# A change to a kernel

A Trainium2 kernel in raw Bass. Each change is traced through the code before it is run; then its result is given, and at the end why.

## The inputs

From the reference program:

~~~python
kernel_name = 'mk_xattn_ffn_d1_seqx_r2_a7a5c8'
~~~

The reference program's inputs, by name, type and shape:

~~~text
x: float32 [2, 2048, 512]
ctx_1024: float32 [2, 154, 512]
L0_xattn_Wq: float32 [512, 512]
L0_xattn_bq: float32 [512]
L0_xattn_Wk: float32 [512, 512]
L0_xattn_bk: float32 [512]
L0_xattn_Wv: float32 [512, 512]
L0_xattn_bv: float32 [512]
L0_xattn_Wo: float32 [512, 512]
L0_xattn_bo: float32 [512]
L0_ffn_wqkv: float32 [2, 512, 1536]
L0_ffn_q_scale: float32 [2, 64]
L0_ffn_k_scale: float32 [2, 64]
L0_ffn_wo: float32 [2, 512, 512]
L0_ffn_ln_g: float32 [2, 512]
L0_ffn_ln_b: float32 [2, 512]
L0_ffn_w1: float32 [2, 512, 2730]
L0_ffn_b1: float32 [2, 2730]
L0_ffn_w2: float32 [2, 1365, 512]
L0_ffn_b2: float32 [2, 512]
~~~

## The kernel

This version passes the check below. Parts that the changes do not touch are left out, as marked.

~~~python
from contextlib import ExitStack
import numpy as np
import concourse.bass as bass
from concourse import mybir
F32 = mybir.dt.float32
F32R = mybir.dt.float32r
ACT = mybir.ActivationFunctionType
ALU = mybir.AluOpType
AX = mybir.AxisListType
P = 128
B, N, D = 2, 2048, 512
T = B * N
DC = D // P
# ... lines 14 to 28 left out
NI = NT // 4
# ... lines 30 to 44 left out
        self.before = l * self.count
# ... lines 46 to 137 left out
def cross_sems(sem):
    s = {f"ld_{x}": [sem(f"x_ld_{x}{half}") for half in range(2)] for x in "kv"}
    for n in ("dv_own", "dv_ve", "pl_rs", "dv_xn", "pe_x", "ac_x", "dv_x", "pe_q", "ac_q", "dv_q", "ctx_out"):
# ... lines 141 to 156 left out
def context_phase(nc, io, ps, ident, sem, dram, neg_half, zero_row, consts_done,
# ... lines 158 to 166 left out
    with ExitStack() as st:
# ... lines 168 to 195 left out
        with nc.Block() as block:
# ... lines 197 to 245 left out
            def _(e):
# ... lines 247 to 271 left out
                e.wait_ge(keep["dv_x"], DC)
# ... lines 273 to 280 left out
                        e.wait_ge(w_ld[n % w.slots], w.landed(n))
                        e.activation(w.hi(n), w.staged(n), ACT.Copy).then_inc(w_hi, 1)
                for c in range(DC):
                    e.wait_ge(pe_t, c + 1)
                    e.activation(cT[0][:, c, :], ps[:, c, 0:BSC], ACT.Copy).then_inc(ac_t, 1)
                round_weights(0, VALUES_W)
                e.wait_ge(ld_small, 48)
                for c in range(DC):
                    e.wait_ge(pe_k, c + 1)
                    e.activation(kT[0][:, c, :], ps[:, 4 + c, 0:BSC], ACT.Identity, bias=bk[:, c:c + 1]).then_inc(ac_k, 1)
                for k in range(DC):
                    e.wait_ge(keep["pe_x"], k + 1)
                    e.activation(xT[0][:, k, :], ps[:, 4 + k, :], ACT.Copy).then_inc(keep["ac_x"], 1)
                keys_in_place(e, 0)
                round_weights(VALUES_W, QUERIES_W)
                for t in range(TT):
                    e.wait_ge(dv_vf, t + 1)
                    e.activation(v[0][:, t, :], v_full[:, t, :], ACT.Copy).then_inc(ac_v, 1)
                    round_weights(QUERIES_W + t, QUERIES_W + t + 1)
                e.wait_ge(keep["pe_q"], 1)
                e.activation(qT[0][:, 0, :], ps[:, TURNS, :], ACT.Identity, bias=bq[:, 0:1]).then_inc(keep["ac_q"], 1)
            @block.vector
            def _(e):
                def rest_of_weights(n0, n1):
                    for n in range(n0, n1):
                        e.wait_ge(w_hi, w.done(n + 1))
                        e.tensor_tensor(w.lo(n), w.staged(n), w.hi(n).bitcast(F32), ALU.subtract).then_inc(w_lo, 1)
                for c in range(DC):
                    e.wait_ge(ac_t, c + 1)
                    e.tensor_tensor(cT[1][:, c, :], ps[:, c, 0:BSC], cT[0][:, c, :].bitcast(F32), ALU.subtract).then_inc(dv_t, 1)
                rest_of_weights(0, KEYS_W)
                e.wait_ge(keep["ld_x"][0], 16)
                for tt in range(GT):
                    ins = e.bn_stats(stats[:, tt, :], x_in[:, 0, tt, :])
                ins.then_inc(keep["dv_own"], 1)
                e.wait_ge(keep["dv_own"], 1)
                for tt in range(GT):
                    e.bn_aggr(mv[:, tt, :], stats[:, tt, :]).then_inc(keep["dv_own"], 1)
                e.wait_ge(keep["dv_own"], 1 + GT)
                e.tensor_scalar(ve[:].rearrange("p (t o) -> p t o", o=1), mv[:, :, 1:2], EPS, None, ALU.add).then_inc(keep["dv_ve"], 1)
                rest_of_weights(KEYS_W, VALUES_W)
                e.wait_ge(keep["pl_rs"], 1)
                for tt in range(GT):
                    e.tensor_scalar(xn[:, tt, :], x_in[:, 0, tt, :], mv[:, tt, 0:1], rs[:, tt:tt + 1],
                                    ALU.subtract, ALU.mult).then_inc(keep["dv_xn"], 1)
                e.wait_ge(ld_small, 48)
                for c in range(DC):
                    e.wait_ge(ac_k, c + 1)
                    e.scalar_tensor_tensor(out=kT[1][:, c, :], in0=ps[:, 4 + c, 0:BSC], scalar=bk[:, c:c + 1],
                                           in1=kT[0][:, c, :].bitcast(F32), op0=ALU.add, op1=ALU.subtract).then_inc(dv_k, 1)
                for k in range(DC):
                    e.wait_ge(keep["ac_x"], k + 1)
                    e.tensor_tensor(xT[1][:, k, :], ps[:, 4 + k, :], xT[0][:, k, :].bitcast(F32), ALU.subtract).then_inc(keep["dv_x"], 1)
                rest_of_weights(VALUES_W, QUERIES_W)
                for t in range(TT + 1):
                    if t < TT:
                        e.wait_ge(pe_v, t + 1)
                        e.tensor_tensor(v_full[:, t, :], ps[0:SCH, t, :], bv[:], ALU.add).then_inc(dv_vf, 1)
                    if t:
                        e.wait_ge(ac_v, t)
                        e.tensor_tensor(v[1][:, t - 1, :], v_full[:, t - 1, :], v[0][:, t - 1, :].bitcast(F32), ALU.subtract).then_inc(dv_v, 1)
                        rest_of_weights(QUERIES_W + t - 1, QUERIES_W + t)
                e.wait_ge(keep["ac_q"], 1)
                e.scalar_tensor_tensor(out=qT[1][:, 0, :], in0=ps[:, TURNS, :], scalar=bq[:, 0:1],
                                       in1=qT[0][:, 0, :].bitcast(F32), op0=ALU.add, op1=ALU.subtract).then_inc(keep["dv_q"], 1)
def cross_phase(nc, io, ps, ident, sem, neg_half, dram, keep, y, ahead):
    ld_small = sem("x_small")
    ld_k, ld_v, dv_own, dv_ve, pl_rs, dv_xn, pe_x, ac_x, dv_x, pe_q, ac_q, dv_q = (keep[n] for n in (
        "ld_k", "ld_v", "dv_own", "dv_ve", "pl_rs", "dv_xn", "pe_x", "ac_x", "dv_x", "pe_q", "ac_q", "dv_q"))
    st_x1, st_y, pl_xb = sem("x_st_x1"), dram["st_y"], sem("x_pl_xb")
    pe_s, dv_max, ac_exp, dv_rc, pl_p = sem("x_pe_s"), sem("x_dv_max"), sem("x_ac_exp"), sem("x_dv_rc"), sem("x_pl_p")
    pe_t, ac_t, dv_t = sem("x_pe_t"), sem("x_ac_t"), sem("x_dv_t")
    pe_o, ac_o, dv_o = sem("x_pe_o"), sem("x_ac_o"), sem("x_dv_o")
    pe_w, dv_x1, dv_y = sem("x_pe_w"), sem("x_dv_x1"), sem("x_dv_y")
    dv_vy, pl_ry = sem("x_dv_vy"), sem("x_pl_ry")
    NS = DC * GT
    NM = DC * QK
    SCALE = float(XD) ** -0.5
    rows_of = [min(P, QW - k * P) for k in range(QK)]
    K_LOADED, V_LOADED = 16 * 2 * QUAD, 16 * 2 * len(SEGMENTS)
# ... lines 361 to 367 stand in the diff
        return next((QK * q + k, X_SLOT[q, k] if x else None) for q in range(DC) for k in range(QK) for x in range(2)
                    if (not x or (q, k) in X_SLOT) and turn(q, k, x) == n)
    wq, wo, k_bd, v_bd, x_in, ld_x = (keep[name] for name in ("wq", "wo", "k_bd", "v_bd", "x_in", "ld_x"))
    with ExitStack() as st:
        def sb(name, shape, dt=F32):
            return st.enter_context(nc.sbuf_tensor(name, shape, dt))
        xT, qT, bq, stats, mv, ve, rs = (keep[n] for n in ("xT", "qT", "bq", "stats", "mv", "ve", "rs"))
        bo = sb("bo_rows", [P, D])
        xn = sb("xn", [P, GT, D])
        stats_y = sb("y_stats", [P, GT, 6])
        mv_y = sb("y_mv", [P, GT, 2])
        ve_y = sb("y_ve", [P, GT])
        rs_y = sb("y_rs", [P, GT])
        mx = sb("x_mx", [P, NS, QUAD])
        nmx = sb("x_nmx", [P, NS, QUAD])
        sm = sb("x_sm", [P, NS, QUAD])
        rc = sb("x_rc", [P, NS, QUAD])
        prob = sb("x_prob", [P, 2, GT, QW])
        pT = [sb(f"xpT_{x}", [P, QK, G], F32R) for x in "hl"]
        oT = [sb(f"xoT_{x}", [P, DC, G], F32R) for x in "hl"]
        class Group:
            def __init__(self, it, before, turn):
                self.it, self.before, self.turn = it, before, turn
                self.first, self.last = it == 0, it == NG - 1
            def slot(self, off):
                return (self.before + off) % XSLOTS
            def round(self, off):
                return self.turn + (self.before + off) // XSLOTS
            def row(self, e, off, late=0):
                return (self.it + off) * G + late
        def run(e, body):
            body(Group(0, 0, 0), None)
            for turn in range((NG - 2) // XSLOTS):
                for s in range(XSLOTS):
                    body(Group(turn * XSLOTS + (1 + s), 1 + s, turn), s)
            body(Group(NG - 1, NG - 1, 0), None)
        with nc.Block() as block:
            @block.sync
            def _(e):
                def rows(ap, r):
                    return ap[bass.ds(r, G), :].rearrange("(t p) d -> p t d", p=P)
                e.dma_start(bo[:], io["bo"].to_broadcast([P, D])).then_inc(ld_small, 16)
                def store_before(g, it):
                    r, r_late = g.row(e, -1), g.row(e, -1, 1)
                    e.wait_ge(dv_x1, GT * it)
                    e.dma_start(rows(dram["x1"], r), x_in[:, g.slot(-1)]).then_inc(st_x1, 16)
                    e.wait_ge(dv_y, GT * it)
                    if it + 2 < NG:
                        e.wait_ge(st_x1, 16 * it)
                        e.dma_start(x_in[:, g.slot(2)], rows(io["x"], (it + 2) * G)).then_inc(ld_x[g.slot(2)], 16)
                    e.dma_start(rows(dram["y"], r), y[:]).then_inc(st_y, 16)
                    late = rows(dram["late"], r_late)
                    if not ends_sequence(it * G):
                        e.dma_start(late, y[:, :, HALF:D]).then_inc(st_y, 16)
                    else:
                        e.dma_start(late[:, 0:GT - 1], y[:, 0:GT - 1, HALF:D]).then_inc(st_y, 16)
                        e.dma_start(late[0:P - 1, GT - 1], y[0:P - 1, GT - 1, HALF:D]).then_inc(st_y, 16)
                def body(g, s):
                    if g.first:
                        return
                    if g.it == SECOND - 1:
                        e.wait_ge(pe_s, NS * g.it + GT * K_HALVES[0][1])
                        load_keys(e, keep, dram, 1, 0)
                    store_before(g, g.it)
                    if g.it == SECOND - 1:
                        e.wait_ge(pe_s, NS * g.it + GT * K_HALVES[1][1])
                        load_keys(e, keep, dram, 1, 1)
                        for half, (_, c1) in enumerate(V_HALVES):
                            e.wait_ge(pe_o, DC * g.it + c1)
                            load_values(e, keep, dram, 1, half)
                load_values(e, keep, dram, 0, 0)
                run(e, body)
                e.wait_ge(st_x1, 16 * (NG - 2))
                e.wait_ge(st_y, 32 * (NG - 3) + 16)
                for t in range(3):
                    load_tile(e, ahead["s"], ahead["h_in"], ahead["dram"], t)
                e.wait_ge(st_x1, 16 * (NG - 1))
                for n in range(ahead["pieces"]):
                    load_piece(e, ahead["s"], ahead["w"], n)
                store_before(Group(NG, NG, 0), NG)
                e.wait_ge(st_x1, 16 * NG)
            @block.gpsimd
            def _(e):
# ... lines 451 to 464 left out
                def body(g, s):
                    for q in range(DC):
                        for k in range(GT):
# ... lines 468 to 471 left out
                            if q == 0 and k == 0 and not (g.first or g.last):
                                root(g.it + 1)
                            if q == 1 and k == 1 and not g.first:
                                root_y(g.it - 1)
                root(1)
                for k in range(GT):
                    divide(0, 0, k)
                e.wait_ge(ld_small, 16)
                for k in range(GT):
                    add_bias(0, 0, k)
                run(e, body)
                root_y(NG - 1)
            @block.tensor
            def _(e):
                def transpose_x(it, k, bank):
                    e.wait_ge(dv_xn, GT * it + GT)
                    for tt in range(GT):
                        last = e.transpose(ps[:, bank, tt * P:(tt + 1) * P], xn[:, tt, k * P:(k + 1) * P], ident[:])
                    last.then_inc(pe_x, 1)
                def bank_of_turn(it, n, last_group):
                    if last_group:
                        e.wait_ge(dv_t, max(NM * it + n - 1, 0))
                    elif n < 2:
                        e.wait_ge(dv_t, max(NM * it + n - 1, 0))
                    else:
                        m, c = in_turn(n - 2)
                        if c is None:
                            e.wait_ge(dv_t, NM * it + m + 1)
                        else:
                            e.wait_ge(dv_x, DC * (it + 1) + c + 1)
                    return 4 + n % 2
                def queries(c, free):
                    free()
                    for k in range(DC):
                        last = split_matmul(e, ps[:, TURNS, :], [x[:, k, c * P:(c + 1) * P] for x in wq],
                                            [x[:, k, :] for x in xT], k == 0, k == DC - 1)
                    last.then_inc(pe_q, 1)
                def scores(it, c, tt):
                    n = GT * c + tt
                    if tt == 0:
                        e.wait_ge(dv_q, DC * it + (c + 1))
                    e.wait_ge(ac_exp, max(NS * it + (n - 1), 0))
                    for pair in range(2):
                        r = slice(64 * pair, 64 * pair + 64)
                        last = split_matmul(e, ps[:, 2 * (n % 2) + pair, 0:2 * SC],
                                            [x[r, c % DC, tt * P:(tt + 1) * P] for x in qT],
                                            [x[r, c % DC, :, :].rearrange("p a s -> p (a s)") for x in k_bd], True, True)
                    last.then_inc(pe_s, 1)
                def transpose_p(it, m, last_group):
                    c, k = divmod(m, QK)
                    if k == 0:
                        e.wait_ge(pl_p, NS * it + GT * (c + 1))
                    bank = bank_of_turn(it, m if last_group else turn(c, k, 0), last_group)
                    for tt in range(GT):
                        last = e.transpose(ps[0:rows_of[k], bank, tt * P:(tt + 1) * P],
                                           prob[:, c % 2, tt, k * P:k * P + rows_of[k]], ident[:])
                    last.then_inc(pe_t, 1)
                def values(it, m):
                    c, k = divmod(m, QK)
                    if k == 0:
                        e.wait_ge(dv_o, DC * it + c)
                    e.wait_ge(dv_t, NM * it + (m + 1))
                    last = split_matmul(e, ps[:, V_BANK, :], [x[0:rows_of[k], c % DC, k, :] for x in v_bd],
                                        [x[0:rows_of[k], k, :] for x in pT], k == 0, k == QK - 1)
                    if k == QK - 1:
                        last.then_inc(pe_o, 1)
                def project(tt, bank, free):
                    free()
                    for c in range(DC):
                        last = split_matmul(e, ps[:, bank, :], [x[:, c, tt * P:(tt + 1) * P] for x in oT],
                                            [x[:, c, :] for x in wo], c == 0, c == DC - 1)
                    last.then_inc(pe_w, 1)
                def body(g, s):
                    it = g.it
                    def q_out(n):
                        return lambda: e.wait_ge(dv_q, DC * it + n)
                    def w_out(n):
                        return lambda: e.wait_ge(dv_x1, GT * it + (n - GT))
                    def reloaded(half, loaded):
                        if it == SECOND:
                            e.wait_ge(half, loaded)
                    for q in range(DC):
                        for k in range(QK):
                            m = QK * q + k
                            if k in (0, 2) and not (g.last and q == DC - 1):
                                scores(it, q + 1, k + 1 if k == 0 else k)
                                if k == 2:
                                    scores(it, q + 1, 3)
                            transpose_p(it, m, g.last)
                            if (q, k) in X_SLOT and not g.last:
                                transpose_x(it + 1, X_SLOT[q, k], bank_of_turn(it, turn(q, k, 1), False))
                            if (q, k) == (0, 1):
                                queries(2, q_out(2))
                            elif (q, k) == (1, 0) and not g.first:
# ... lines 566 to 575 stand in the diff
                                values(it, m - 1)
                            elif k >= 2:
                                if k == 2 and q in (0, DC - 1):
                                    reloaded(ld_v[q // (DC - 1)], V_LOADED if q else 2 * V_LOADED)
                                values(it, m - 2)
                            if k == GT and not (g.last and q >= DC - 2):
                                if (q, it) == (DC - 2, SECOND - 1):
                                    e.wait_ge(ld_k[0], K_LOADED)
                                if q == 0:
                                    reloaded(ld_k[1], K_LOADED)
                                scores(it, q + 2, 0)
                            if (q, k) == (0, 2) and not g.first:
                                e.wait_ge(dv_o, DC * it)
                                project(0, TURNS, q_out(3))
                            elif (q, k) in ((0, 3), (0, 4)) and not g.first:
                                project(k - 2, TURNS, w_out(k - 2))
                def nothing():
                    pass
                scores(0, 0, 0)
                scores(0, 0, 1)
                queries(1, nothing)
                scores(0, 0, 2)
                scores(0, 0, 3)
                scores(0, 1, 0)
                e.wait_ge(ld_v[0], V_LOADED)
                run(e, body)
                values(NG, -2)
                values(NG, -1)
                e.wait_ge(dv_o, DC * NG)
                for tt in range(GT):
                    project(tt, tt, nothing)
            @block.scalar
            def _(e):
                def hi_x(it, k, bank):
                    e.wait_ge(pe_x, DC * it + k + 1)
                    e.activation(xT[0][:, k, :], ps[:, bank, :], ACT.Copy).then_inc(ac_x, 1)
                def hi_q(it, c):
                    e.wait_ge(pe_q, DC * it + (c + 1))
                    e.activation(qT[0][:, c % DC, :], ps[:, TURNS, :], ACT.Identity, bias=bq[:, c % DC:c % DC + 1]).then_inc(ac_q, 1)
                def exps(it, c, tt):
                    n = (GT * c + tt) % NS
                    e.wait_ge(dv_max, NS * it + (GT * c + tt + 1))
                    for r in range(QUAD):
                        ins = e.activation(prob[:, c % 2, tt, r * SC:(r + 1) * SC],
                                           ps[:, 2 * (n % 2) + r // 2, (r % 2) * SC:(r % 2 + 1) * SC], ACT.Exp,
                                           bias=nmx[:, n, r:r + 1], scale=SCALE, accum_out=sm[:, n, r:r + 1])
                    ins.then_inc(ac_exp, 1)
                def hi_p(it, m, bank):
                    k = m % QK
                    e.wait_ge(pe_t, NM * it + m + 1)
                    e.activation(pT[0][0:rows_of[k], k, :], ps[0:rows_of[k], bank, :], ACT.Copy).then_inc(ac_t, 1)
                def hi_o(it, c):
                    e.wait_ge(pe_o, DC * it + (c + 1))
                    e.activation(oT[0][:, c % DC, :], ps[:, V_BANK, :], ACT.Copy).then_inc(ac_o, 1)
                def body(g, s):
                    it = g.it
                    for q in range(DC):
                        more = not (g.last and q == DC - 1)
# ... lines 634 to 640 stand in the diff
                                hi_x(it + 1, X_SLOT[q, k], 4 + turn(q, k, 1) % 2)
                            if k in (0, 2, 3) and more:
                                exps(it, q + 1, max(k, 1))
                            if k == GT and not (g.last and q >= DC - 2):
                                exps(it, q + 2, 0)
                exps(0, 0, 0)
                exps(0, 0, 1)
                hi_q(0, 1)
                exps(0, 0, 2)
                exps(0, 0, 3)
                exps(0, 1, 0)
                run(e, body)
                hi_o(NG, -1)
            @block.vector
            def _(e):
                own = [0, 0]
                def mark(ins):
                    ins.then_inc(dv_own, 1)
                    own[0] += 1
                def settle():
                    e.wait_ge(dv_own, own[1] + own[0])
                def moments(slot, times, tiles):
                    if 0 in tiles:
                        e.wait_ge(ld_x[slot], times * 16 + 16)
                    for tt in tiles:
                        ins = e.bn_stats(stats[:, tt, :], x_in[:, slot, tt, :])
                    if GT - 1 in tiles:
                        mark(ins)
                        settle()
                        for tt in range(GT):
                            mark(e.bn_aggr(mv[:, tt, :], stats[:, tt, :]))
                        settle()
                        e.tensor_scalar(ve[:].rearrange("p (t o) -> p t o", o=1), mv[:, :, 1:2], EPS, None, ALU.add).then_inc(dv_ve, 1)
                def normalise(it, slot, tiles):
                    e.wait_ge(pl_rs, it + 1)
                    for tt in tiles:
                        e.tensor_scalar(xn[:, tt, :], x_in[:, slot, tt, :], mv[:, tt, 0:1], rs[:, tt:tt + 1],
                                        ALU.subtract, ALU.mult).then_inc(dv_xn, 1)
                def lo_x(it, k, bank):
                    e.wait_ge(ac_x, DC * it + k + 1)
                    e.tensor_tensor(xT[1][:, k, :], ps[:, bank, :], xT[0][:, k, :].bitcast(F32), ALU.subtract).then_inc(dv_x, 1)
                def lo_q(it, c):
                    e.wait_ge(ac_q, DC * it + (c + 1))
                    e.scalar_tensor_tensor(out=qT[1][:, c % DC, :], in0=ps[:, TURNS, :], scalar=bq[:, c % DC:c % DC + 1],
                                           in1=qT[0][:, c % DC, :].bitcast(F32), op0=ALU.add, op1=ALU.subtract).then_inc(dv_q, 1)
                def maxima(it, c, tt):
                    n = (GT * c + tt) % NS
                    e.wait_ge(pe_s, NS * it + (GT * c + tt + 1))
                    b0 = 2 * (n % 2)
                    mark(e.tensor_reduce(mx[:, n, :].rearrange("p (a r) -> p a r", a=2),
                                         ps[:, b0:b0 + 2, 0:2 * SC].rearrange("p a (r s) -> p a r s", r=2), AX.X, ALU.max))
                    settle()
                    e.tensor_scalar(nmx[:, n, :], mx[:, n, :], -SCALE, None, ALU.mult).then_inc(dv_max, 1)
                def recip(it, c, tt):
                    n = (GT * c + tt) % NS
                    e.wait_ge(ac_exp, NS * it + (GT * c + tt + 1))
                    e.reciprocal(rc[:, n, :], sm[:, n, :]).then_inc(dv_rc, 1)
                def lo_p(it, m, bank):
                    k = m % QK
                    e.wait_ge(ac_t, NM * it + m + 1)
                    e.tensor_tensor(pT[1][0:rows_of[k], k, :], ps[0:rows_of[k], bank, :],
                                    pT[0][0:rows_of[k], k, :].bitcast(F32), ALU.subtract).then_inc(dv_t, 1)
                def lo_o(it, c):
                    e.wait_ge(ac_o, DC * it + (c + 1))
                    e.tensor_tensor(oT[1][:, c % DC, :], ps[:, V_BANK, :], oT[0][:, c % DC, :].bitcast(F32), ALU.subtract).then_inc(dv_o, 1)
                def add_x1(it, slot, tt, bank):
                    if tt == 0:
                        e.wait_ge(pl_xb, GT * it + GT)
                    e.wait_ge(pe_w, GT * it + (tt + 1))
                    e.tensor_tensor(x_in[:, slot, tt, :], ps[:, bank, :], x_in[:, slot, tt, :], ALU.add).then_inc(dv_x1, 1)
                def moments_y(it, slot, tt):
                    e.wait_ge(dv_x1, GT * it + (tt + 1))
                    mark(e.bn_stats(stats_y[:, tt, :], x_in[:, slot, tt, :]))
                    settle()
                    mark(e.bn_aggr(mv_y[:, tt, :], stats_y[:, tt, :]))
                    if tt == GT - 1:
                        settle()
                        e.tensor_scalar(ve_y[:].rearrange("p (t o) -> p t o", o=1), mv_y[:, :, 1:2], EPS, None, ALU.add).then_inc(dv_vy, 1)
                def finish(it, slot, tt):
                    if tt == 0:
                        e.wait_ge(pl_ry, it + 1)
                        e.wait_ge(st_y, 32 * it + (16 if it * G >= N else 0))
                    e.tensor_scalar(y[:, tt, :], x_in[:, slot, tt, :], mv_y[:, tt, 0:1], rs_y[:, tt:tt + 1],
                                    ALU.subtract, ALU.mult).then_inc(dv_y, 1)
                def body(g, s):
                    it, old = g.it, not g.first
                    own[0], own[1] = 0, OWN_BEFORE if g.first else OWN * it + (OWN_BEFORE + OWN_FIRST - OWN) - (LEAD if g.last else 0)
                    for q in range(DC):
                        more = not (g.last and q == DC - 1)
                        for k in range(QK):
# ... lines 731 to 737 stand in the diff
                            if k == 1 and (q or old):
                                lo_o(it, q - 1)
                            if k in (0, 1, 3, 4) and more:
                                recip(it, q + 1, (0, 1, None, 2, 3)[k])
                            lo_p(it, QK * q + k, 4 + (QK * q + k if g.last else turn(q, k, 0)) % 2)
                            if (q, k) in X_SLOT and not g.last:
                                lo_x(it + 1, X_SLOT[q, k], 4 + turn(q, k, 1) % 2)
                            if k == 2 and more:
                                maxima(it, q + 1, 3)
                            if k == GT and not (g.last and q >= DC - 2):
                                maxima(it, q + 2, 0)
                            if (q, k) in ((0, 1), (0, 2)) and not g.last:
                                normalise(it + 1, g.slot(1), (0, 1) if k == 1 else (2, 3))
                            if x1_of is not None and old:
                                moments_y(it - 1, g.slot(-1), x1_of)
                            if (q, k) in ((1, 2), (2, 2)) and old:
                                for tt in ((0, 1) if q == 1 else (2, 3)):
                                    finish(it - 1, g.slot(-1), tt)
                            if (q, k) in ((DC - 1, 2), (DC - 1, 4)) and it + 2 < NG:
                                moments(g.slot(2), g.round(2), (0, 1) if k == 2 else (2, 3))
                    assert it + 2 >= NG or own[0] == (OWN_FIRST if g.first else OWN), own[0]
                own[0] = LEAD
                maxima(0, 0, 0)
                maxima(0, 0, 1)
                moments(1, 0, range(GT))
                recip(0, 0, 0)
                lo_q(0, 1)
                maxima(0, 0, 2)
                recip(0, 0, 1)
                maxima(0, 0, 3)
                recip(0, 0, 2)
                recip(0, 0, 3)
                maxima(0, 1, 0)
                assert own[0] == OWN_BEFORE
                run(e, body)
                lo_o(NG, -1)
                slot = (NG - 1) % XSLOTS
                for tt in range(GT):
                    add_x1(NG - 1, slot, tt, tt)
                    moments_y(NG - 1, slot, tt)
                for tt in range(GT):
                    finish(NG - 1, slot, tt)
def attention_sems(sem):
    s = {n: [sem(f"a_{n}{u}") for u in range(4)] for n in ("ld_h", "ld_rot", "ld_y", "st")}
    for n in ("ld_small", "k_copy", "dv_own", "pe_h", "ac_h", "dv_h", "pe_qkv", "ac_sq", "dv_ssq", "pl_rn", "dv_norm",
              "pl_tab", "pl_m1", "pl_m2", "pl_rot", "ac_v", "dv_v", "pe_r", "ac_r", "dv_r", "pe_s", "dv_s", "ac_exp", "dv_rc", "dv_p",
              "pe_t", "ac_t", "dv_t", "pe_o", "ac_o", "dv_o", "pe_w", "dv_y"):
        s[n] = sem(f"a_{n}")
    s["w_ld"], s["w_hi"], s["w_lo"] = [sem(f"w_attn_ld{k}") for k in range(SLOTS["w_attn"])], sem("w_attn_hi"), sem("w_attn_lo")
    return s
def attention_pieces(io, stage, l):
    def weight(name):
        src = io[name].rearrange("l k n -> (l k) n")
        return [src[bass.ds(l * D + k * P, P), :] for k in range(DC)]
    return Pieces(stage.rearrange("p (s d) -> p s d", d=D), SLOTS["w_attn"],
                  [a[:, j * D:(j + 1) * D] for j in range(3) for a in weight("wqkv")] + weight("wo"), l)
def load_tile(e, s, h_in, dram, t):
    e.dma_start(h_in[:, t % 4, 0:HALF], dram["src"][bass.ds(t * P, P), 0:HALF]).then_inc(s["ld_h"][t % 4], 16)
    e.dma_start(h_in[:, t % 4, HALF:D], dram["src_late"][bass.ds(t * P, P), :]).then_inc(s["ld_h"][t % 4], 16)
def attention_phase(nc, io, ps, ident, s, neg_half, l, h_in, y_in, w, dram, ahead):
    LH = NT * HEADS
    with ExitStack() as st:
        def sb(name, shape, dt=F32):
            return st.enter_context(nc.sbuf_tensor(f"{name}{l}", shape, dt))
        wqkv = [sb(f"wqkv_{x}", [P, DC, 3 * D], F32R) for x in "hl"]
        wo = [sb(f"wo_{x}", [P, DC, D], F32R) for x in "hl"]
        hT = [sb(f"hT_{x}", [P, DC, P], F32R) for x in "hl"]
        qT = [sb(f"qT_{x}", [P, 2, DC, P], F32R) for x in "hl"]
        kT = [sb(f"kT_{x}", [P, DC, 6, P], F32R) for x in "hl"]
        v = [sb(f"v_{x}", [P, 4, D], F32R) for x in "hl"]
        pT = [sb(f"pT_{x}", [P, 4, KEYS], F32R) for x in "hl"]
        oT = [sb(f"oT_{x}", [P, DC, P], F32R) for x in "hl"]
        rot = sb("rot", [P, 4, 4, DH])
        qk_scale = sb("qk_scale", [P, 4, DH])
        sq = sb("sq", [P, 2, D])
        ssq = sb("ssq", [P, 2, HEADS])
        rn = sb("rn", [P, 2, HEADS])
        qk = sb("qk", [P, 2, D])
        m1 = sb("m1", [P, 2, D])
        m2 = sb("m2", [P, 2, D])
# ... lines 818 to 850 left out
        with nc.Block() as block:
# ... lines 852 to 956 left out
            def _(e):
# ... lines 958 to 1044 left out
                for t in range(NT):
                    for p in range(4):
# ... lines 1047 to 1054 left out
                        elif p == 1:
                            transpose_h(t + 2)
                            output(t - 1)
                        elif p == 2:
# ... lines 1059 to 1066 left out
            def _(e):
# ... lines 1068 to 1131 left out
                for t in range(NT):
                    for p in range(4):
                        if p == 0:
                            hi_o(t - 1, 1)
                        elif p == 2:
# ... lines 1137 to 1143 left out
                        elif p == 1:
                            hi_h(t + 2)
                        elif p == 2:
# ... lines 1147 to 1152 left out
            def _(e):
# ... lines 1154 to 1241 left out
                for t in range(NT):
                    for p in range(4):
                        if p == 0:
                            norms(t + 1, 1)
                        elif p == 2:
                            residual(t - 1)
                        elif p == 3:
# ... lines 1249 to 1253 left out
                        elif p == 1:
                            lo_v(t + 1)
                        elif p == 2:
# ... lines 1257 to 1265 left out
                        elif p == 1:
                            lo_h(t + 2)
                        elif p == 2:
# ... lines 1269 to 1277 left out
def ffn_sems(sem):
    s = {n: sem(f"f_{n}") for n in (
        "ld_small", "ld_in", "ld_res", "st", "dv_own", "dv_ve", "pl_rs", "dv_z", "pe_x", "ac_x", "dv_xh", "dv_x",
# ... lines 1281 to 1296 left out
    before = l * (32 * NG + 16)
# ... lines 1298 to 1328 left out
def ffn_phase(nc, io, ps, ident, s, l, t_in, res, w, dram, ahead):
# ... lines 1330 to 1336 left out
    with ExitStack() as st:
# ... lines 1338 to 1373 left out
        with nc.Block() as block:
# ... lines 1375 to 1450 left out
            def _(e):
                def transpose_x(g, k, behind):
# ... lines 1453 to 1455 left out
                    elif behind is not None:
# ... lines 1457 to 1460 left out
                def hidden(g, m):
# ... lines 1462 to 1464 left out
                    for x in range(2):
# ... lines 1466 to 1468 left out
                        for k in range(DC):
                            if m == 0 and x == 0:
                                e.wait_ge(s["dv_x"], at(DC, g, k + 1))
# ... lines 1472 to 1511 left out
            def _(e):
# ... lines 1513 to 1519 left out
                def affine(g, k):
                    e.wait_ge(s["pe_x"], at(DC, g, k + 1))
                    e.wait_ge(s["dv_x"], at(DC, g, k - 1))
# ... lines 1523 to 1546 left out
            def _(e):
# ... lines 1548 to 1553 left out
                def split_x(g, k):
# ... lines 1555 to 1557 left out
                    e.tensor_tensor(xT[1][:, k, :], x_full[:, k % 2, :], xT[0][:, k, :].bitcast(F32), ALU.subtract).then_inc(s["dv_x"], 1)
# ... lines 1559 to 1602 left out
def window_masks():
    q, k = np.arange(P)[:, None], np.arange(KEYS)[None, :] - 2 * P
    mask = np.where((k <= q) & (q <= k + WIN), np.float32(0), np.float32(MASKED)).astype(np.float32)
    first = np.repeat(mask[None, None, :, 0:2 * P], NI, 0).repeat(2, 1)
    for i in range(0, NI, NI // B):
        first[i, 0] = MASKED
        first[i, 1, :, 0:P] = MASKED
    return mask, np.ascontiguousarray(first.reshape(NI * 2 * P, 2 * P))
# ... lines 1611 to 1639 left out
~~~

## The check

Each version is built for the chip and then run in the instruction-level simulator with its race detector on. The run must end, and the outputs must be finite and agree with the reference within bounds. A version can fail by a data race, a semaphore race, a deadlock, NaN or inf, wrong values, a read of memory that it has not written, or a refusal by the build. The simulator fills memory that was never written with NaN and refuses most reads of bytes that still belong to an earlier tile.

## Change 1, to the kernel above

~~~diff
--- before.py
+++ after.py
@@ -361,7 +361,7 @@
     LEAD = 1 + GT
     OWN_BEFORE, OWN_FIRST, OWN = 2 * LEAD + GT + 1, LEAD + NS, LEAD + NS + 2 * GT
     SECOND = N // G
-    X_SLOT = {(1, 3): 0, (1, 4): 1, (2, 0): 2, (2, 1): 3}
+    X_SLOT = {(1, 2): 0, (1, 3): 1, (1, 4): 2, (2, 0): 3}
     def turn(q, k, x):
         return QK * q + k + sum((a, b) < (q, k) for a, b in X_SLOT) + x
     def in_turn(n):
@@ -566,10 +566,10 @@
                                 project(3, TURNS, w_out(3))
                             elif (q, k) == (1, 2):
                                 queries(3, q_out(3) if g.first else w_out(4))
-                            elif (q, k) == (2, 2) and not g.last:
+                            elif (q, k) == (2, 1) and not g.last:
                                 e.wait_ge(dv_x, DC * it + 2 * DC)
                                 queries(0, q_out(4))
-                            elif (q, k) == (3, 2) and not g.last:
+                            elif (q, k) == (3, 1) and not g.last:
                                 queries(1, q_out(5))
                             if k == 0 and not (g.first and q == 0):
                                 values(it, m - 2)
@@ -634,7 +634,7 @@
                         for k in range(QK):
                             if k == 1 and not (g.first and q == 0):
                                 hi_o(it, q - 1)
-                            if k == (2 if q == 0 else 3) and (q < 2 or not g.last):
+                            if k == (3 if q == 1 else 2) and (q < 2 or not g.last):
                                 hi_q(it, q + 2)
                             hi_p(it, QK * q + k, 4 + (QK * q + k if g.last else turn(q, k, 0)) % 2)
                             if (q, k) in X_SLOT and not g.last:
@@ -731,7 +731,7 @@
                             x1_of = {(0, 3): 0, (0, 4): 1, (1, 0): 2, (1, 1): 3}.get((q, k))
                             if x1_of is not None and old:
                                 add_x1(it - 1, g.slot(-1), x1_of, TURNS)
-                            if k == (2 if q == 0 else 3) and (q < 2 or not g.last):
+                            if k == (3 if q == 1 else 2) and (q < 2 or not g.last):
                                 lo_q(it, q + 2)
                             if k in (0, 2) and more:
                                 maxima(it, q + 1, max(k, 1))
~~~

### Trace

1. Hunks in order.
 - X_SLOT moves the four next-group transposes from (1,3),(1,4),(2,0),(2,1) to (1,2),(1,3),(1,4),(2,0). It touches `turn`, the banks 4 and 5, and xT chunks.
 - PE: `queries(0)` moves (2,2)→(2,1), `queries(1)` (3,2)→(3,1); bank TURNS, `pe_q`. `queries(3)` stays at (1,2).
 - Scalar: `hi_q` moves to k = 2 for q = 2, 3; it stays at 3 for q = 1 and 2 for q = 0. qT[0], `ac_q`.
 - Vector: `lo_q` the same; qT[1], `dv_q`.

2. Turn numbers, with QK = 5 (k runs to GT = 4). New: (1,1) is 6; (1,2) is 7, its x turn 8; (1,3) 9 and 10; (1,4) 11 and 12; (2,0) 13 and 14; (2,1) 15. Do the engines agree on banks? PE returns `4 + n % 2`; `hi_p`, `lo_p`, `hi_x`, `lo_x` all use `4 + turn(...) % 2`. They derive from the same dictionary, so turn 8 is bank 4 on all three. Reuse: turn 8 waits on in_turn(6), m = 6, `dv_t` >= NM*it + 7, which is `lo_p(it, 6)` at (1,1) on vector. Turn 10 waits on turn 8's chunk 0, `dv_x` >= DC*(it+1) + 1. The bank protocol holds.

3. Is xn ready one slot earlier? `transpose_x(it+1, …)` waits `dv_xn` >= GT*(it+1) + GT. `normalise(it + 1, …)` stands at (0,1) and (0,2) on vector, ahead of anything at (1,2). No circular wait comes from it.

4. Does `queries(0)` at (2,1) have its inputs? `e.wait_ge(dv_x, DC * it + 2 * DC)`: for it = 0 the value 8. `lo_x` of chunk 3 now sits at (2,0) on vector, so 8 is reached without needing anything PE issues after (2,1). `q_out(4)` waits `dv_q` >= 4*it + 4, from `lo_q(it, 3)` at (1,3). TURNS is therefore drained before it is overwritten. That move closes.

5. `queries(1)` at (3,1): `q_out(5)` needs `lo_q(it, 4)`, now at (2,2). `hi_q(it, 5)` at (3,2) overwrites qT chunk 1, whose last readers are `scores(it, 1, …)`, issued by (0,2). At (3,2) ACT has passed `exps(it, 3, …)`, whose inputs come through `dv_max` from `pe_s` counts beyond those scores, so they are complete. The same holds for chunk 0 at (2,2). `scores(it, 4, 0)` at (2,4) waits `dv_q` 4*it + 5, supplied at (2,2). No cycle.

6. xT has a single copy: who still reads group it's xT when chunk 0 of it+1 is written? On PE at (1,2) the order is `transpose_p(it, 7)`, then
 `if (q, k) in X_SLOT and not g.last: transpose_x(it + 1, 0, …)`,
 and then `elif (q, k) == (1, 2): queries(3, …)`. `queries(3)` multiplies `[x[:, k, :] for x in xT]` for k = 0..3, still group it's data. So the last read of the old xT is now issued after the transpose that licenses its overwriting.

7. What does the overwriting wait for? On scalar, `hi_x` has `e.wait_ge(pe_x, DC * it + k + 1)` and then `e.activation(xT[0][:, k, :], …)`. For it = 0 the call is `hi_x(1, 0, 4)`, waiting `pe_x` >= 5, raised by the last transpose of `transpose_x`, ahead of `queries(3)`. Earlier ACT waits: `hi_p(0, 7)` needs `pe_t` 8, also raised before `queries(3)`. The wait on `pe_q` for query 3 is in `hi_q(it, 3)`, which for q = 1 is at k = 3, one step after `hi_x` at (1,2). In the version before, `hi_q(it, 3)` at (1,3) preceded `hi_x` at (1,3) on the same queue, and its `pe_q` >= 4*it + 4 covered this read; the new slot loses that cover.

8. Could PE's own wait rescue it? `queries(3)` waits on `dv_q` 3 in the first group or `dv_x1` >= GT*it later. Those delay PE and do not hold ACT. The Trainium skill's architecture overview says engines run in parallel and are ordered only by semaphores. So the ACT write of xT[0][:, 0, :] and the PE reads of it are unordered.

9. The low half: `lo_x(it+1, 0)` waits only `ac_x`, and at (1,2) it also precedes vector's `lo_q(it, 3)` at (1,3). xT[1][:, 0, :] is overwritten under `queries(3)` in the same way. Chunk 1, at (1,3), follows `hi_q(it, 3)` and is safe. The fault is met in group 0 and in every group except the last.

10. Does anything stop earlier? Steps 2 to 5 show no deadlock, no new operand form, and no size change. Query 3 could also take a new chunk 0 and give wrong values, but the unordered pair is there on every schedule and is met in the first group. Forecast: a data race on xT chunk 0 between ACT's `hi_x` (and vector's `lo_x`) and PE's `queries(3)`.

Verdict before the run: it fails with a data race (chance of passing: 4 in 100).

### Result

The version failed with a data race.

~~~text
RaceCondition: Single-core race (core 0)
WRITE(xT_h) without proper synchronization with prior op READ(xT_h) which is PE instruction #290, but this WRITE is only synchronized with PE instructions through #287.
Prior Instruction I-1148 :  PE Matmult out=[dt.float32@banks_set+3584:[[4096, 128], [1, 512]]] in=[dt.float32r@xT_h_set:[[2048, 128], [1, 512]], dt.float32r@wq_l_set+384:[[2048, 128], [1, 128]]] start_tensor_calc=False stop_tensor_calc=False tile_size=(128, 128) tile_position=(0, 0) 
Current Instruction I-4472 : ACT Activation wait:S[x_pe_x]>=5 out=[dt.float32r@xT_h_set:[[2048, 128], [1, 512]]] in=[dt.float32@banks_set+2048:[[4096, 128], [1, 512]], 0, 1, 0] func=ActivationFunctionType.Copy  update:S[x_ac_x]++1
~~~

## Trying a fix

Step 7 found it: I-4472 is `hi_x(1, 0, 4)`, waiting `x_pe_x` >= 5 and so covering PE through #287, while `queries(3)` reads `xT_h` at #290. `hi_x` has to wait for query 3's `pe_q`; `lo_x` (step 9) then follows through `ac_x`.

~~~diff
--- before.py
+++ after.py
@@ -608,4 +608,5 @@
             def _(e):
                 def hi_x(it, k, bank):
+                    e.wait_ge(pe_q, DC * it)
                     e.wait_ge(pe_x, DC * it + k + 1)
                     e.activation(xT[0][:, k, :], ps[:, bank, :], ACT.Copy).then_inc(ac_x, 1)
~~~

`hi_x` is called with the next group's number, so `DC * it` is the count that `hi_q(it - 1, 3)` awaits: 4 in the first call. All old `xT` reads then precede both overwrites. The new risk is a circular wait, but `queries(3)` needs only `dv_q` 3 or `dv_x1` from vector work no later than (1,1), which needs nothing from ACT at (1,2). Left-out pool lines leave slight doubt. Chance of passing: 93 in 100.

The patched version passed the check.

The pass confirms that one wait in `hi_x` is enough under the simulator's detector; the patched version was not run on a chip. It is a cure, since `lo_x` follows through `ac_x`. All of change 1 stays, but chunk 0's copy no longer overlaps `queries(3)`; for chunks 1 to 3 the count was already awaited by `hi_q`. By the printed lines, issuing `queries(3)` before `transpose_x` would also serve.

## Why change 1 failed

The deciding rule is from the Trainium skill's architecture overview: only semaphores order engines. Its PSUM page adds that matmuls complete in program order, so `pe_q` on query 3's last matmul covers all its reads. A chip could give wrong values: query 3 could take the next group's chunk 0 (not run).

The trace in hindsight. The forecast was right; steps 6 and 7 decided it, and both hold. The turn numbers (8 and 10 for chunks 0 and 1) and the waits 8 and 4*it + 5 recount correctly. QK = 5 rests on left-out lines, though the five-entry recip tuple supports it; step 3 leans on Pool code partly left out.

The result settles the high half. The low half of step 9 is not named by the message; it follows from `lo_x` waiting only `ac_x` and standing before `lo_q(it, 3)` on its queue. Wrong values, step 10's other possibility, were not seen in a run.

To carry over. When a transpose whose semaphore licenses overwriting a single-copy operand is moved earlier, check that every matmul still reading the old contents is issued before it, or that a wait, direct or through another engine's semaphore, holds the overwriting engine until that matmul has completed.
